# A change to a kernel

A Trainium2 kernel in Tile for eight cores. Each change is traced through the code before it is run; then its result is given, and at the end why.

## The inputs

From the reference program:

~~~python
kernel_name = 'mk_flamingo_gated_d1_seqx_r4_30e847'
~~~

The reference program's inputs, by name, type and shape, before any split over the cores:

~~~text
x: bfloat16 [4, 1024, 256]
ctx_1024: bfloat16 [4, 154, 256]
g_xattn: bfloat16 [1]
g_ffn: bfloat16 [1]
L0_xattn_w_q: bfloat16 [256, 256]
L0_xattn_w_k: bfloat16 [256, 256]
L0_xattn_w_v: bfloat16 [256, 256]
L0_xattn_w_o: bfloat16 [256, 256]
L0_ffn_router_w: bfloat16 [8, 256]
L0_ffn_router_b: bfloat16 [8]
L0_ffn_expert_w: bfloat16 [8, 256, 256]
L0_ffn_expert_b: bfloat16 [8, 256]
~~~

## The kernel

This version passes the check below.

~~~python
import numpy as np
from concourse import mybir, replica_groups as rg
from concourse.libnrt import PhysicalAddress
from concourse.masks import make_identity
import concourse.bass as bass
ET = mybir.EngineType
A = mybir.AluOpType
AF = mybir.ActivationFunctionType
AX = mybir.AxisListType
GROUP = [list(range(8))]
BF = mybir.dt.bfloat16
F32 = mybir.dt.float32
NT = 4
KV = 154
NR = KV - 128
EPS = 1e-5
STAG = 3.0
W = 0.1
def input_shard_spec():
    ab = ("core_a", "core_b")
    return {
        "x": (ab, "hbm", None),
        "ctx_1024": (ab, None, None),
        "L0_ffn_expert_w": (("core_a", "core_b", "hbm"), None, None),
        "L0_ffn_expert_b": (("core_a", "core_b", "hbm"), None),
    }
def _consts():
    p = np.arange(128)
    c = np.zeros((128, 40), np.float32)
    c[:, 0] = (p % 32 == 16) | (p % 32 == 17)
    c[:, 1] = -0.5
    c[:, 2] = EPS
    for j in range(4):
        c[:, 4 + j] = (p // 32 == j)
        c[:, 8 + j] = (p // NR == j)
    for e in range(8):
        c[:, 12 + e] = 2.0 ** (7 - e)
        c[:, 28 + e] = (-1.0) ** (e + 1)
    c[:, 20:24] = EPS
    c[:, 24:28] = -0.5
    return c
class Sched:
    def __init__(self, free, slots):
        self.ops, self.free, self.slots = {}, dict(free), dict(slots)
    def op(self, name, engs, deps=(), takes=None, holds=(), at=0.0, lat=None):
        self.ops[name] = dict(name=name, engs=engs, deps=[d for d in deps if d], takes=takes, holds=list(holds), at=at,
                              idx=len(self.ops), extra=lat or 0.0)
    @staticmethod
    def hop(a, b):
        if a == b:
            return {"PE": 0.0, "DVE": 0.06, "ACT": 0.04, "Pool": 0.1}.get(a, 0.0)
        return 0.2
    def plan(self, w=0.1, bias={}):
        ops = self.ops
        users = {n: [] for n in ops}
        for o in ops.values():
            for d in o["deps"]:
                users[d].append(o["name"])
        tail = {}
        def path(n):
            if n not in tail:
                o = ops[n]
                dur = min(v[0] for v in o["engs"].values()) + o["extra"]
                tail[n] = dur + max([path(u) + 0.15 for u in users[n]], default=0.0)
            return tail[n]
        for n in ops:
            path(n)
        tail = {n: v + bias.get(n, 0.0) for n, v in tail.items()}
        left = {n: sum(1 for u in ops.values() if n in u["holds"]) for n in ops}
        done, busy, order = {}, dict(self.free), []
        slots = {k: [(0.0, i) for i in range(v)] for k, v in self.slots.items()}
        self.slot = {}
        todo = list(ops)
        while todo:
            best = None
            for n in todo:
                o = ops[n]
                if any(d not in done for d in o["deps"]):
                    continue
                if o["takes"] and not slots[o["takes"]]:
                    continue
                ready = o["at"]
                if o["takes"]:
                    ready = max(ready, min(slots[o["takes"]])[0])
                for e, (dur, _) in o["engs"].items():
                    t = max(busy[e], ready)
                    for d in o["deps"]:
                        t = max(t, done[d][1] + self.hop(done[d][0], e) + ops[d]["extra"])
                    key = (t + (dur if len(o["engs"]) > 1 else min(v[0] for v in o["engs"].values())) * 0.5 - w * tail[n], o["idx"])
                    if best is None or key < best[0]:
                        best = (key, n, e, t, dur)
            assert best, sorted(todo)
            _, n, e, t, dur = best
            o = ops[n]
            todo.remove(n)
            busy[e] = t + dur
            done[n] = (e, t + dur)
            if o["takes"]:
                sl = min(slots[o["takes"]])
                self.slot[n] = sl[1]
                slots[o["takes"]].remove(sl)
            for h in o["holds"]:
                left[h] -= 1
                if left[h] == 0:
                    end = max(done[u][1] for u in ops if u in done and h in ops[u]["holds"]) + 0.2
                    slots[ops[h]["takes"]].append((end, self.slot[h]))
            order.append((t, len(order), n, e))
        self.trace = sorted(order)
        self.end = {n: done[n][1] for n in ops}
        return max(done[n][1] + ops[n]["extra"] for n in ops)
    def run(self):
        for t, _, n, e in self.trace:
            self.ops[n]["engs"][e][1]()
def kernel(tc, ins, outs):
    nc = tc.nc
    out = outs[0]
    x_d, ctx_d = ins["x"], ins["ctx_1024"]
    outv = out.rearrange("b s d -> (b s) d").rearrange("(r p t) d -> t p r d", r=8, p=128)
    V, S, G, T = nc.vector, nc.scalar, nc.gpsimd, nc.tensor
    with (
        tc.sbuf_pool(name="w", bufs=1) as wp,
        tc.psum_pool(name="psc", bufs=2) as psc,
        tc.psum_pool(name="pm", bufs=4) as pmp,
        tc.manual_schedule(engines={ET.PE, ET.Activation, ET.DVE, ET.SP, ET.Pool}),
    ):
        def mm(o, l, r, start=True, stop=True, **k):
            return T.matmul(o, l, r, start=start, stop=stop, **k)
        def sb(nm, shape, dt=BF):
            return wp.tile(shape, dt, name=nm)
        def big():
            return psc.tile([128, 2, 512], F32, name="sc")
        def misc(shape, dt=F32):
            return pmp.tile(shape, dt, name="ms")
        ident = sb("ident", [128, 128])
        make_identity(nc, ident[:])
        epsc = sb("epsc", [128, 2], F32)
        mhalf = sb("mhalf", [128, 2], F32)
        G.memset(epsc[:], EPS)
        G.memset(mhalf[:], -0.5)
        x_sb = sb("x_sb", [128, NT, 256])
        xv = x_d[0].rearrange("(p t) d -> p t d", p=128)
        ctx_sb = sb("ctx_sb", [77, 2, 256])
        wraw = {nm: sb(f"w{nm}_raw", [128, 2, 256]) for nm in "kqvo"}
        we_raw = sb("we_raw", [128, 2, 256])
        cst = sb("cst", [128, 40], F32)
        gg = sb("gg", [128, 2])
        rw_sb = sb("rw_sb", [8, 256])
        rb_b = sb("rb_b", [128, 8])
        eb_sb = sb("eb_sb", [128, 2])
        def wsrc(nm):
            return ins[f"L0_xattn_w_{nm}"].rearrange("(c p) d -> p c d", p=128)
        nc.sync.dma_start(out=x_sb[:, 0:2], in_=xv[:, 0:2])
        nc.sync.dma_start(out=ctx_sb[:], in_=ctx_d[0].rearrange("(p j) d -> p j d", j=2))
        nc.sync.dma_start(out=wraw["k"][:], in_=wsrc("k"))
        nc.sync.dma_start(out=wraw["q"][:], in_=wsrc("q"))
        nc.sync.dma_start(out=x_sb[:, 2:4], in_=xv[:, 2:4])
        nc.sync.dma_start(out=wraw["v"][:], in_=wsrc("v"))
        nc.sync.dma_start(out=wraw["o"][:], in_=wsrc("o"))
        nc.sync.dma_start(out=we_raw[:], in_=ins["L0_ffn_expert_w"][0].rearrange("(c p) d -> p c d", p=128))
        nc.sync.dma_start(out=rw_sb[:], in_=ins["L0_ffn_router_w"][:, :])
        nc.sync.dma_start(out=eb_sb[:], in_=ins["L0_ffn_expert_b"][0].rearrange("(c p) -> p c", p=128))
        cst_d = nc.inline_tensor(_consts(), name="cst_masks")
        G.dma_start(out=cst[:], in_=cst_d[:, :])
        G.dma_start(out=gg[:, 0:1], in_=ins["g_xattn"][:].unsqueeze(0).to_broadcast([128, 1]))
        G.dma_start(out=gg[:, 1:2], in_=ins["g_ffn"][:].unsqueeze(0).to_broadcast([128, 1]))
        G.dma_start(out=rb_b[:], in_=ins["L0_ffn_router_b"][:].unsqueeze(0).to_broadcast([128, 8]))
        wT = {nm: sb(f"w{nm}T", [128, 2, 512]) for nm in "qk"}
        wT["v"] = sb("wvT", [128, 2, 256])
        wT["o"] = sb("woT", [128, 2, 256])
        dum = sb("dum", [128, 512])
        V.memset(dum[:], 0.0)
        warm = sb("warm", [128, 1], F32)
        S.activation(warm[:], dum[:, 0:1], AF.Exp)
        V.memset(wT["k"][:], 0.0)
        V.memset(wT["q"][:], 0.0)
        ctxT = sb("ctxT", [128, 2, 128 + 4 * NR])
        vaug = sb("vaug", [128, 16, 17])
        vrem = sb("vrem", [4 * NR, 4, 4, 17])
        V.memset(vaug[:], 1.0)
        kp = sb("kp", [128, 4, KV])
        krem = sb("krem", [128, 4, 4, NR])
        qT = sb("qT", [128, NT, 4, 128])
        tg = sb("tg", [128, 2], F32)
        G_ = [sb(f"G{t}", [128, 20]) for t in range(NT)]
        for t in range(NT):
            V.memset(G_[t][:, 0:1], 0.0)
        rmR = cst[:, 4:8].unsqueeze(1).unsqueeze(3)
        rmB = cst[0:4 * NR, 8:12]
        def transposes(raw, o=None):
            pt = misc([128, 2, 256], BF)
            for dc in range(2):
                for oc in range(2):
                    T.transpose(pt[:, dc, 128 * oc:128 * oc + 128], raw[:, oc, 128 * dc:128 * dc + 128], ident[:])
            return pt
        def hpad(nm):
            return wT[nm][:].rearrange("p c (g w) -> p (c g) w", w=32)[:, :, 0:16]
        wz = misc([128, 512])
        for _ in range(5):
            mm(wz[:], dum[:, 0:128], dum[:])
        P = [sb(f"P{t}", [128, 20, 128]) for t in range(NT)]
        On = [sb(f"On{t}", [128, 16, 16]) for t in range(NT)]
        OT = [sb(f"OT{t}", [128, 2, 128]) for t in range(NT)]
        x1b = [sb(f"x1b{t}", [128, 256]) for t in range(NT)]
        x1T = [sb(f"x1T{t}", [128, 2, 128]) for t in range(NT)]
        xm = [sb(f"xm{t}", [128, 4, 2, 128]) for t in range(NT)]
        mB = [sb(f"mB{t}", [128, 5, 128]) for t in range(NT)]
        yy = [sb(f"y{t}", [128, 256], F32) for t in range(NT)]
        yz = [sb(f"yz{t}", [128, 256], F32) for t in range(NT)]
        sm = [sb(f"sm{t}", [128, 96], F32) for t in range(NT)]
        land = [sb(f"land{t}", [128, 8, 256]) for t in range(NT)]
        weT = sb("weT_all", [128, 8, 512])
        weT_own = sb("weT_own", [128, 2, 256])
        rwT = sb("rwT", [128, 2, 8])
        mv = sb("mv1", [128, NT, 2], F32)
        rstd1 = sb("rstd1", [128, NT], F32)
        ve1 = sb("ve1", [128, NT], F32)
        st1 = sb("st1", [128, NT, 6], F32)
        xn = [sb(f"xn{t}", [128, 256]) for t in range(NT)]
        xnT = [sb(f"xnT{t}", [128, 2, 128]) for t in range(NT)]
        wsum = sb("wsum", [128, 4], F32)
        V.memset(wsum[:], 0.0)
        wec = sb("wec", [128, 2, 256])
        rwc = sb("rwc", [8, 256])
        with tc.collective(replica_groups=GROUP, shared_outs=[weT[:]] + [l[:] for l in land], sems=1 + NT) as cc:
            q = Sched({"PE": 2.4, "ACT": 1.5, "DVE": 2.1, "Pool": 3.0}, {"ms": 4, "sc": 2})
            H = {}
            def copy(dst, src, n, f32, scale=None):
                def act():
                    if scale is None:
                        S.copy(dst(), src())
                    else:
                        S.activation(dst(), src(), AF.Copy, scale=scale)
                def dve():
                    if scale is None:
                        V.tensor_copy(dst(), src())
                    else:
                        V.tensor_scalar(out=dst(), in0=src(), scalar1=scale, scalar2=None, op0=A.mult)
                return {"ACT": (0.05 + n / 1200, act), "DVE": (0.065 + n / (960 if f32 or scale is not None else 1920), dve)}
            def evac(name, src, dst, view, n, f32, deps=(), only=None, scale=None):
                e = copy(dst, view, n, f32, scale)
                if only:
                    e = {only: e[only]}
                q.op(name, e, [src, *deps], holds=[src])
            def p_ctr():
                H["ctr"] = pt = misc([128, 2, 2, 80], BF)
                for j in range(2):
                    for c in range(2):
                        T.transpose(pt[:, c, j, 0:77], ctx_sb[:, j, 128 * c:128 * c + 128], ident[:77, :77])
            q.op("ctr", {"PE": (0.35, p_ctr)}, takes="ms", at=2.7)
            evac("ctxT", "ctr", lambda: ctxT[:, :, 0:KV].rearrange("p c (j s) -> p c j s", j=2),
                 lambda: H["ctr"][:, :, :, 0:77], 308, False)
            def wtr(nm, raw, at, deps=()):
                def f():
                    H[nm + "tr"] = transposes(raw)
                q.op(nm + "tr", {"PE": (0.4, f)}, deps, takes="ms", at=at)
            wtr("k", wraw["k"], 3.1)
            wtr("q", wraw["q"], 3.5)
            wtr("v", wraw["v"], 4.4)
            wtr("o", wraw["o"], 4.8)
            for nm in "kq":
                evac(f"w{nm}T", nm + "tr", lambda nm=nm: hpad(nm),
                     lambda nm=nm: H[nm + "tr"][:].rearrange("p c (g w) -> p (c g) w", w=16), 512, False)
            evac("wvT", "vtr", lambda: wT["v"][:], lambda: H["vtr"][:], 512, False)
            q.op("tg", {"ACT": (0.1, lambda: S.activation(tg[:], gg[:], AF.Tanh))}, at=5.2)
            evac("woT", "otr", lambda: wT["o"][:], lambda: H["otr"][:], 512, False, deps=["tg"], scale=tg[:, 0:1])
            def p_kmm():
                H["kmm"] = kps = big()
                for c in range(4):
                    for dc in range(2):
                        mm(kps[:, c // 2, 256 * (c % 2):256 * (c % 2) + KV], wT["k"][:, dc, 128 * c:128 * c + 128],
                           ctxT[:, dc, 0:KV], start=dc == 0, stop=dc == 1)
            q.op("kmm", {"PE": (0.7, p_kmm)}, ["wkT", "ctxT"], takes="sc")
            q.op("kp", {"ACT": (0.66, lambda: S.activation(
                kp[:], H["kmm"][:].rearrange("p b (c k) -> p (b c) k", c=2)[:, :, 0:KV], AF.Identity, bias=cst[:, 0:1]))},
                ["kmm"], holds=["kmm"])
            def p_crep():
                for j in range(1, 4):
                    G.tensor_copy(ctxT[:, :, 128 + NR * j:128 + NR * j + NR], ctxT[:, :, 128:KV])
            q.op("crep", {"Pool": (0.5, p_crep)}, ["ctxT"])
            q.op("krem", {"Pool": (0.84, lambda: G.tensor_tensor(
                out=krem[:], in0=kp[:, :, 128:KV].unsqueeze(2).to_broadcast([128, 4, 4, NR]),
                in1=rmR.to_broadcast([128, 4, 4, NR]), op=A.mult))}, ["kp"])
            q.op("vrem1", {"Pool": (0.14, lambda: G.tensor_copy(
                vrem[:, :, :, 16], rmB.unsqueeze(1).to_broadcast([4 * NR, 4, 4])))}, at=4.0)
            def p_vmm():
                H["vmm"] = vps = misc([128, 256])
                for dc in range(2):
                    mm(vps[:], ctxT[:, dc, 0:128], wT["v"][:, dc, :], start=dc == 0, stop=dc == 1)
            def p_rmm():
                H["rmm"] = vrp = misc([4 * NR, 256])
                for dc in range(2):
                    mm(vrp[:], ctxT[:, dc, 128:128 + 4 * NR], wT["v"][:, dc, :], start=dc == 0, stop=dc == 1)
            q.op("vmm", {"PE": (0.3, p_vmm)}, ["wvT", "ctxT"], takes="ms")
            evac("vaug", "vmm", lambda: vaug[:, :, 0:16], lambda: H["vmm"][:].rearrange("p (h d) -> p h d", h=16), 256, True)
            q.op("rmm", {"PE": (0.3, p_rmm)}, ["wvT", "crep"], takes="ms")
            q.op("vrem", {"DVE": (0.335, lambda: V.tensor_tensor(
                out=vrem[:, :, :, 0:16], in0=H["rmm"][:].rearrange("p (u j d) -> p u j d", u=4, j=4),
                in1=rmB.unsqueeze(1).unsqueeze(3).to_broadcast([4 * NR, 4, 4, 16]), op=A.mult))}, ["rmm"], holds=["rmm"])
            def p_wsum():
                V.reduce_sum(out=wsum[:, 0:2], in_=we_raw[:], axis=AX.X)
            wj = sb("wj", [128, 256])
            def a_wsum():
                for o in range(2):
                    S.activation(wj[:], we_raw[:, o], AF.Copy, accum_out=wsum[:, o:o + 1])
            q.op("wsum", {"DVE": (0.6, p_wsum), "ACT": (0.85, a_wsum)}, at=5.3)
            q.op("wsum2", {"DVE": (0.33, lambda: V.reduce_sum(out=wsum[0:8, 2:3], in_=rw_sb[:], axis=AX.X)),
                           "ACT": (0.42, lambda: S.activation(wj[0:8], rw_sb[:], AF.Copy, accum_out=wsum[0:8, 2:3]))}, at=5.4)
            q.op("wsum3", {"DVE": (0.07, lambda: V.tensor_scalar(
                out=wsum[:, 0:3], in0=wsum[:, 0:3], scalar1=1.0 / 256, scalar2=None, op0=A.mult))}, ["wsum", "wsum2"])
            q.op("wsum4", {"DVE": (0.07, lambda: V.scalar_tensor_tensor(
                out=wsum[:, 0:2], in0=eb_sb[:], scalar=-1.0 / 256, in1=wsum[:, 0:2], op0=A.mult, op1=A.add))}, ["wsum3"])
            q.op("wec", {"Pool": (1.0, lambda: G.tensor_tensor(
                out=wec[:], in0=we_raw[:], in1=wsum[:, 0:2].unsqueeze(2).to_broadcast([128, 2, 256]), op=A.subtract))}, ["wsum4"])
            q.op("rwc", {"Pool": (0.57, lambda: G.tensor_tensor(
                out=rwc[:], in0=rw_sb[:], in1=wsum[0:8, 2:3].to_broadcast([8, 256]), op=A.subtract))}, ["wsum3"])
            wtr("e", wec, 0.0, ["wec"])
            evac("weT", "etr", lambda: weT_own[:], lambda: H["etr"][:], 512, False)
            inc = []
            def p_bc():
                inc.append(cc.remote_dma_broadcast_einops(weT[:], weT_own[:].rearrange("p c o -> p (c o)"),
                                                          remote_sem=cc.sems[0], repeat="R p f -> S p R f"))
            q.op("bc", {"Pool": (0.1, p_bc)}, ["weT"], lat=3.5)
            q.op("bcw", {"Pool": (0.05, lambda: cc.wait_inc(cc.sems[0], inc[0], acquire=[weT[:]]))}, ["bc"])
            def p_rtr():
                H["rtr"] = pt = misc([128, 2, 8], BF)
                for dc in range(2):
                    T.transpose(pt[:, dc, :], rwc[:, 128 * dc:128 * dc + 128], ident[:8, :8])
            q.op("rtr", {"PE": (0.1, p_rtr)}, ["rwc"], takes="ms")
            evac("rwT", "rtr", lambda: rwT[:], lambda: H["rtr"][:], 16, False)
            for t in range(NT):
                q.op(f"st{t}", {"DVE": (0.335, lambda t=t: V.bn_stats(st1[:, t], x_sb[:, t, :]))}, at=2.4 if t < 2 else 4.0)
                q.op(f"ag{t}", {"DVE": (0.08, lambda t=t: V.bn_aggr(mv[:, t, :], st1[:, t]))}, [f"st{t}"])
            def p_rs(a, n):
                s_ = slice(a, a + n)
                G.tensor_tensor(out=ve1[:, s_], in0=mv[:, s_, 1], in1=epsc[:, 0:n], op=A.add)
                G.tensor_tensor(out=rstd1[:, s_], in0=ve1[:, s_], in1=mhalf[:, 0:n], op=A.pow)
            q.op("rs0", {"Pool": (0.75, lambda: p_rs(0, 1))}, ["ag0"])
            q.op("rs1", {"Pool": (0.75, lambda: p_rs(1, 1))}, ["ag1"])
            q.op("rs2", {"Pool": (0.9, lambda: p_rs(2, 2))}, ["ag2", "ag3"])
            for t in range(NT):
                def p_xn(t, e):
                    e.tensor_scalar(out=xn[t][:], in0=x_sb[:, t, :], scalar1=mv[:, t, 0:1], scalar2=rstd1[:, t:t + 1],
                                    op0=A.subtract, op1=A.mult)
                q.op(f"xn{t}", {"DVE": (0.256, lambda t=t: p_xn(t, V)), "Pool": (1.19, lambda t=t: p_xn(t, G))},
                     [f"rs{min(t, 2)}"])
                def p_xtr(t=t):
                    H[f"xtr{t}"] = pt = misc([128, 2, 128], BF)
                    for dc in range(2):
                        T.transpose(pt[:, dc, :], xn[t][:, 128 * dc:128 * dc + 128], ident[:])
                q.op(f"xtr{t}", {"PE": (0.2, p_xtr)}, [f"xn{t}"], takes="ms")
                evac(f"xnT{t}", f"xtr{t}", lambda t=t: xnT[t][:], lambda t=t: H[f"xtr{t}"][:], 256, False)
                def p_q(t=t):
                    H[f"q{t}"] = qp = misc([128, 4, 128])
                    for c in range(4):
                        for dc in range(2):
                            mm(qp[:, c, :], wT["q"][:, dc, 128 * c:128 * c + 128], xnT[t][:, dc, :], start=dc == 0, stop=dc == 1)
                q.op(f"q{t}", {"PE": (0.55, p_q)}, [f"xnT{t}", "wqT"], takes="ms")
                evac(f"qT{t}", f"q{t}", lambda t=t: qT[:, t], lambda t=t: H[f"q{t}"][:], 512, True)
            def p_s(t, i):
                H[f"s{t}{i}"] = sc = big()
                scv = sc[:].rearrange("p b (u n) -> p b u n", u=4)
                for c in range(4):
                    if i < 2:
                        for b in range(2):
                            r = 2 * i + b
                            mm(scv[:, b, c, :], kp[32 * r:32 * r + 32, c, 0:128], qT[32 * r:32 * r + 32, t, c, :])
                    else:
                        mm(scv[0:4 * NR, 0, c, :], krem[:, c], qT[:, t, c, :])
            def p_e(t, i):
                sc = H[f"s{t}{i}"]
                if i < 2:
                    S.activation(P[t][:, 8 * i:8 * i + 8, :], sc[:].rearrange("p b (u n) -> p (b u) n", u=4), AF.Exp, scale=0.25)
                else:
                    S.activation(P[t][0:4 * NR, 16:20, :], sc[0:4 * NR, 0].rearrange("p (u n) -> p u n", u=4), AF.Exp, scale=0.25)
            def p_pv(t):
                H[f"pv{t}"] = O = misc([128, 16, 17])
                k = 0
                for r in range(4):
                    for c in range(4):
                        mm(O[:, 4 * c + r, :], P[t][:, 4 * r + c, :], vaug[:, 4 * c + r, :], start=k == 0, stop=False,
                           skip_group_check=True)
                        k += 1
                for c in range(4):
                    mm(O[:, 4 * c:4 * c + 4, :], P[t][0:4 * NR, 16 + c, :], vrem[:, c], start=False, stop=c == 3,
                       skip_group_check=True)
            def p_otr(t):
                H[f"ot{t}"] = pt = misc([128, 2, 128], BF)
                Onf = On[t][:].rearrange("p h d -> p (h d)")
                for dc in range(2):
                    T.transpose(pt[:, dc, :], Onf[:, 128 * dc:128 * dc + 128], ident[:])
            def p_wo(t):
                H[f"x1{t}"] = xp = misc([128, 256])
                mm(xp[:], ident[:], x_sb[:, t, :], start=True, stop=False)
                for dc in range(2):
                    mm(xp[:], OT[t][:, dc, :], wT["o"][:, dc, :], start=False, stop=dc == 1)
            def p_tx(t):
                H[f"tx{t}"] = pt = misc([128, 2, 128], BF)
                for dc in range(2):
                    T.transpose(pt[:, dc, :], x1b[t][:, 128 * dc:128 * dc + 128], ident[:])
            def p_lr(t):
                H[f"lr{t}"] = lp = misc([128, 8])
                for dc in range(2):
                    mm(lp[:], x1T[t][:, dc, :], rwT[:, dc, :], start=dc == 0, stop=dc == 1)
            def p_mask(t):
                H[f"mp{t}"] = mp = misc([128, 5, 128], BF)
                for j in range(5):
                    T.transpose(mp[:, j, :], G_[t][:, 12 + j:13 + j].to_broadcast([128, 128]), ident[:])
            def p_z(t, j):
                if j == 0:
                    H[f"z{t}"] = misc([128, 2, 256])
                Z = H[f"z{t}"]
                for dc in range(2):
                    mm(Z[:], xm[t][:, j, dc, :], weT[:, 2 * j:2 * j + 2, 256 * dc:256 * dc + 256],
                       start=(j == 0 and dc == 0), stop=(j == 3 and dc == 1))
            for t in range(NT):
                m = sm[t]
                D = cst[:, 12:20]
                def p_rstd(m=m):
                    G.tensor_tensor(out=m[:, 24:25], in0=m[:, 23:24], in1=epsc[:, 0:1], op=A.add)
                    G.tensor_tensor(out=m[:, 25:26], in0=m[:, 24:25], in1=mhalf[:, 0:1], op=A.pow)
                def p_std(t=t, m=m):
                    G.tensor_tensor(out=m[:, 26:27], in0=m[:, 24:25], in1=m[:, 25:26], op=A.mult)
                    G.tensor_tensor(out=G_[t][:, 16:17], in0=m[:, 26:27], in1=m[:, 22:23], op=A.subtract)
                    G.tensor_tensor(out=m[:, 27:28], in0=m[:, 25:26], in1=tg[:, 1:2], op=A.mult)
                def p_sel(m=m):
                    G.tensor_tensor(out=m[:, 32:33], in0=m[:, 27:28], in1=m[:, 36:37], op=A.mult)
                    G.tensor_tensor(out=m[:, 34:35], in0=m[:, 32:33], in1=m[:, 33:34], op=A.mult)
                    G.tensor_tensor(out=m[:, 35:36], in0=m[:, 32:33], in1=m[:, 34:35], op=A.subtract)
                for i in range(3):
                    q.op(f"s{t}{i}", {"PE": (0.3, lambda t=t, i=i: p_s(t, i))}, [f"qT{t}", "kp" if i < 2 else "krem"], takes="sc")
                    q.op(f"e{t}{i}", {"ACT": ((0.904, 0.904, 0.478)[i], lambda t=t, i=i: p_e(t, i))}, [f"s{t}{i}"], holds=[f"s{t}{i}"])
                q.op(f"pv{t}", {"PE": (0.62, lambda t=t: p_pv(t))}, [f"e{t}{i}" for i in range(3)] + ["vaug", "vrem", "vrem1"], takes="ms")
                q.op(f"rc{t}", {"DVE": (0.165, lambda t=t, m=m: V.reciprocal(m[:, 0:16], H[f"pv{t}"][:, :, 16]))}, [f"pv{t}"], holds=[f"pv{t}"])
                q.op(f"on{t}", {"DVE": (0.335, lambda t=t, m=m: V.tensor_tensor(
                    out=On[t][:], in0=H[f"pv{t}"][:, :, 0:16], in1=m[:, 0:16].unsqueeze(2).to_broadcast([128, 16, 16]),
                    op=A.mult))}, [f"rc{t}"], holds=[f"pv{t}"])
                q.op(f"ot{t}", {"PE": (0.2, lambda t=t: p_otr(t))}, [f"on{t}"], takes="ms")
                evac(f"OT{t}", f"ot{t}", lambda t=t: OT[t][:], lambda t=t: H[f"ot{t}"][:], 256, False)
                q.op(f"x1{t}", {"PE": (0.42, lambda t=t: p_wo(t))}, [f"OT{t}", "woT"], takes="ms")
                evac(f"x1b{t}", f"x1{t}", lambda t=t: x1b[t][:], lambda t=t: H[f"x1{t}"][:], 256, True, only="ACT")
                q.op(f"bn{t}", {"DVE": (0.335, lambda t=t, m=m: V.bn_stats(m[:, 16:22], x1b[t][:]))}, [f"x1b{t}"])
                q.op(f"ba{t}", {"DVE": (0.08, lambda m=m: V.bn_aggr(m[:, 22:24], m[:, 16:22]))}, [f"bn{t}"])
                q.op(f"rstd{t}", {"Pool": (0.75, p_rstd)}, [f"ba{t}"])
                q.op(f"std{t}", {"Pool": (0.45, p_std)}, [f"rstd{t}", "tg"])
                q.op(f"tx{t}", {"PE": (0.2, lambda t=t: p_tx(t))}, [f"x1b{t}"], takes="ms")
                evac(f"x1T{t}", f"tx{t}", lambda t=t: x1T[t][:], lambda t=t: H[f"tx{t}"][:], 256, False)
                q.op(f"lr{t}", {"PE": (0.06, lambda t=t: p_lr(t))}, [f"x1T{t}", "rwT"], takes="ms")
                q.op(f"lg{t}", {"DVE": (0.14, lambda t=t, m=m: V.scalar_tensor_tensor(
                    out=m[:, 40:48], in0=H[f"lr{t}"][:], scalar=m[:, 25:26], in1=rb_b[:], op0=A.mult, op1=A.add))},
                    [f"lr{t}", f"rstd{t}"], holds=[f"lr{t}"])
                q.op(f"mx{t}", {"DVE": (0.08, lambda m=m: V.reduce_max(out=m[:, 28:29], in_=m[:, 40:48], axis=AX.X))}, [f"lg{t}"])
                q.op(f"s8{t}", {"DVE": (0.14, lambda m=m, D=D: V.scalar_tensor_tensor(
                    out=m[:, 48:56], in0=m[:, 40:48], scalar=m[:, 28:29], in1=D, op0=A.is_equal, op1=A.mult,
                    accum_out=m[:, 29:30]))}, [f"mx{t}"])
                q.op(f"G{t}", {"DVE": (0.13, lambda t=t, m=m, D=D: V.tensor_scalar(
                    out=G_[t][:, 1:9], in0=D, scalar1=m[:, 29:30], scalar2=None, op0=A.is_le))}, [f"s8{t}"])
                q.op(f"o4{t}", {"DVE": (0.08, lambda t=t: V.tensor_tensor(
                    out=G_[t][:, 12:16], in0=G_[t][:, 2:10:2], in1=G_[t][:, 0:8:2], op=A.subtract))}, [f"G{t}"])
                q.op(f"b1{t}", {"DVE": (0.14, lambda m=m, D=D: V.scalar_tensor_tensor(
                    out=m[:, 72:80], in0=D, scalar=m[:, 29:30], in1=cst[:, 28:36], op0=A.is_le, op1=A.mult,
                    accum_out=m[:, 33:34]))}, [f"s8{t}"])
                q.op(f"dd{t}", {"Pool": (0.15, lambda m=m: G.tensor_tensor(
                    out=m[:, 56:64], in0=m[:, 40:48], in1=m[:, 28:29].to_broadcast([128, 8]), op=A.subtract))}, [f"mx{t}"])
                q.op(f"ex{t}", {"ACT": (0.2, lambda m=m: S.activation(
                    m[:, 64:72], m[:, 56:64], AF.Exp, accum_out=m[:, 31:32]))}, [f"dd{t}"])
                q.op(f"rp{t}", {"DVE": (0.075, lambda m=m: V.reciprocal(m[:, 36:37], m[:, 31:32]))}, [f"ex{t}"])
                q.op(f"sel{t}", {"Pool": (0.5, p_sel)}, [f"rp{t}", f"b1{t}", f"std{t}"])
                q.op(f"mp{t}", {"PE": (0.35, lambda t=t: p_mask(t))}, [f"o4{t}", f"std{t}"], takes="ms")
                evac(f"mB{t}", f"mp{t}", lambda t=t: mB[t][:], lambda t=t: H[f"mp{t}"][:], 640, False)
                q.op(f"xc{t}", {"DVE": (0.2, lambda t=t: V.tensor_tensor(
                    out=x1T[t][:], in0=x1T[t][:], in1=mB[t][:, 4:5, :].to_broadcast([128, 2, 128]), op=A.add))},
                    [f"mB{t}", f"x1T{t}", f"lr{t}"])
                q.op(f"xm{t}", {"DVE": (0.6, lambda t=t: V.tensor_tensor(
                    out=xm[t][:], in0=x1T[t][:].unsqueeze(1).to_broadcast([128, 4, 2, 128]),
                    in1=mB[t][:, 0:4].unsqueeze(2).to_broadcast([128, 4, 2, 128]), op=A.mult))}, [f"xc{t}"])
                for j in range(4):
                    q.op(f"z{t}" if j == 0 else f"z{t}_{j}", {"PE": (0.53, lambda t=t, j=j: p_z(t, j))},
                         [f"xm{t}", "bcw"] if j == 0 else [f"z{t}" if j == 1 else f"z{t}_{j - 1}"],
                         takes="ms" if j == 0 else None)
                fin = dict(lat=4.0 + STAG * (NT - 1 - t))
                if t < NT - 1:
                    q.op(f"y{t}", {"ACT": (0.264, lambda t=t, m=m: S.activation(
                        yy[t][:], H[f"z{t}"][:, 0, :], AF.Copy, scale=m[:, 35:36]))}, [f"z{t}_3", f"sel{t}"], holds=[f"z{t}"])
                    q.op(f"y1{t}", {"DVE": (0.4, lambda t=t, m=m: V.scalar_tensor_tensor(
                        out=yz[t][:], in0=H[f"z{t}"][:, 1, :], scalar=m[:, 34:35], in1=x1b[t][:], op0=A.mult, op1=A.add))},
                        [f"y{t}"], holds=[f"z{t}"])
                    q.op(f"o{t}", {"Pool": (0.6, lambda t=t: G.tensor_tensor(
                        out=land[t][:, 0, :], in0=yz[t][:], in1=yy[t][:], op=A.add))}, [f"y1{t}"], **fin)
                else:
                    q.op(f"y{t}", {"DVE": (0.4, lambda t=t, m=m: V.scalar_tensor_tensor(
                        out=yy[t][:], in0=H[f"z{t}"][:, 0, :], scalar=m[:, 35:36], in1=x1b[t][:], op0=A.mult, op1=A.add))},
                        [f"z{t}_3", f"sel{t}"], holds=[f"z{t}"])
                    q.op(f"o{t}", {"DVE": (0.4, lambda t=t, m=m: V.scalar_tensor_tensor(
                        out=land[t][:, 0, :], in0=H[f"z{t}"][:, 1, :], scalar=m[:, 34:35], in1=yy[t][:], op0=A.mult,
                        op1=A.add))}, [f"y{t}"], holds=[f"z{t}"], **fin)
            q.plan(W)
            q.run()
            for arm in tc.SwitchCoreId([ET.Pool, ET.SP], n=128):
                r = arm.logical % 8
                phys0 = rg.logical_to_physical_core_id(arm.logical - r, 0)
                dst = PhysicalAddress.from_phys(phys0)
                if r != 0:
                    mask_ = rg.get_dma_mask_from_physical(int(arm), phys0)
                    for t in range(NT):
                        cc.remote_dma(land[t][:, r, :], land[t][:, 0, :], remote_sem=cc.sems[1 + t], pid=dst.pnc,
                                      routing_id=dst.rid, dma_engine_mask=mask_)
                else:
                    cc.wait_entry_barrier(synchronizes=[])
                    tot = 0
                    for q in range(1, 8):
                        ph = rg.logical_to_physical_core_id(arm.logical + q, 0)
                        tot += bin(rg.get_dma_mask_from_physical(ph, phys0)).count("1")
                    for t in range(NT):
                        cc.wait_inc(cc.sems[1 + t], tot, acquire=[land[t][:]])
                        nc.sync.dma_start(out=outv[t], in_=land[t][:])
~~~

## The check

Each version is built for the chip and then run in the instruction-level simulator with its race detector on. The run must end, and the outputs must be finite and agree with the reference within bounds. A version can fail by a data race, a semaphore race, a deadlock, NaN or inf, wrong values, a read of memory that it has not written, or a refusal by the build. The simulator fills memory that was never written with NaN and refuses most reads of bytes that still belong to an earlier tile. Tile gives a tile its slot at its first write; tiles of one tag take their slots in the order in which the code first writes them, while other ready work may be reordered; a deadlock over slots is found when the kernel is built.

## Change 1, to the kernel above

~~~diff
--- before.py
+++ after.py
@@ -208,6 +208,7 @@
         yz = [sb(f"yz{t}", [128, 256], F32) for t in range(NT)]
         sm = [sb(f"sm{t}", [128, 96], F32) for t in range(NT)]
         land = [sb(f"land{t}", [128, 8, 256]) for t in range(NT)]
+        fin = [sb(f"fin{t}", [128, 256]) for t in range(NT - 1)]
         weT = sb("weT_all", [128, 8, 512])
         weT_own = sb("weT_own", [128, 2, 256])
         rwT = sb("rwT", [128, 2, 8])
@@ -222,7 +223,7 @@
         wec = sb("wec", [128, 2, 256])
         rwc = sb("rwc", [8, 256])
         with tc.collective(replica_groups=GROUP, shared_outs=[weT[:]] + [l[:] for l in land], sems=1 + NT) as cc:
-            q = Sched({"PE": 2.4, "ACT": 1.5, "DVE": 2.1, "Pool": 3.0}, {"ms": 4, "sc": 2})
+            q = Sched({"PE": 2.4, "ACT": 1.5, "DVE": 2.1, "Pool": 3.0, "SP": 0.0}, {"ms": 4, "sc": 2})
             H = {}
             def copy(dst, src, n, f32, scale=None):
                 def act():
@@ -315,7 +316,7 @@
                 out=rwc[:], in0=rw_sb[:], in1=wsum[0:8, 2:3].to_broadcast([8, 256]), op=A.subtract))}, ["wsum3"])
             wtr("e", wec, 0.0, ["wec"])
             evac("weT", "etr", lambda: weT_own[:], lambda: H["etr"][:], 512, False)
-            inc = []
+            inc, incs = [], []
             def p_bc():
                 inc.append(cc.remote_dma_broadcast_einops(weT[:], weT_own[:].rearrange("p c o -> p (c o)"),
                                                           remote_sem=cc.sems[0], repeat="R p f -> S p R f"))
@@ -477,7 +478,6 @@
                     q.op(f"z{t}" if j == 0 else f"z{t}_{j}", {"PE": (0.53, lambda t=t, j=j: p_z(t, j))},
                          [f"xm{t}", "bcw"] if j == 0 else [f"z{t}" if j == 1 else f"z{t}_{j - 1}"],
                          takes="ms" if j == 0 else None)
-                fin = dict(lat=4.0 + STAG * (NT - 1 - t))
                 if t < NT - 1:
                     q.op(f"y{t}", {"ACT": (0.264, lambda t=t, m=m: S.activation(
                         yy[t][:], H[f"z{t}"][:, 0, :], AF.Copy, scale=m[:, 35:36]))}, [f"z{t}_3", f"sel{t}"], holds=[f"z{t}"])
@@ -485,31 +485,39 @@
                         out=yz[t][:], in0=H[f"z{t}"][:, 1, :], scalar=m[:, 34:35], in1=x1b[t][:], op0=A.mult, op1=A.add))},
                         [f"y{t}"], holds=[f"z{t}"])
                     q.op(f"o{t}", {"Pool": (0.6, lambda t=t: G.tensor_tensor(
-                        out=land[t][:, 0, :], in0=yz[t][:], in1=yy[t][:], op=A.add))}, [f"y1{t}"], **fin)
+                        out=fin[t][:], in0=yz[t][:], in1=yy[t][:], op=A.add))}, [f"y1{t}"])
+                    q.op(f"send{t}", {"Pool": (0.1, lambda t=t: incs.append(cc.remote_dma_broadcast_einops(
+                        land[t][:], fin[t][:], remote_sem=cc.sems[1 + t], repeat="R p f -> S p R f")))}, [f"o{t}"], lat=2.6)
                 else:
                     q.op(f"y{t}", {"DVE": (0.4, lambda t=t, m=m: V.scalar_tensor_tensor(
                         out=yy[t][:], in0=H[f"z{t}"][:, 0, :], scalar=m[:, 35:36], in1=x1b[t][:], op0=A.mult, op1=A.add))},
                         [f"z{t}_3", f"sel{t}"], holds=[f"z{t}"])
                     q.op(f"o{t}", {"DVE": (0.4, lambda t=t, m=m: V.scalar_tensor_tensor(
                         out=land[t][:, 0, :], in0=H[f"z{t}"][:, 1, :], scalar=m[:, 34:35], in1=yy[t][:], op0=A.mult,
-                        op1=A.add))}, [f"y{t}"], holds=[f"z{t}"], **fin)
+                        op1=A.add))}, [f"y{t}"], holds=[f"z{t}"])
+            def nothing():
+                pass
+            q.op("send3", {"Pool": (0.8, nothing)}, ["o3", "send2"] + [f"sel{t}" for t in range(NT)], lat=1.3)
+            for t in range(NT):
+                q.op(f"store{t}", {"SP": (1.5, nothing)}, [f"send{t}"] + ([f"store{t - 1}"] if t else []))
             q.plan(W)
             q.run()
+            last = NT - 1
             for arm in tc.SwitchCoreId([ET.Pool, ET.SP], n=128):
                 r = arm.logical % 8
                 phys0 = rg.logical_to_physical_core_id(arm.logical - r, 0)
                 dst = PhysicalAddress.from_phys(phys0)
                 if r != 0:
-                    mask_ = rg.get_dma_mask_from_physical(int(arm), phys0)
-                    for t in range(NT):
-                        cc.remote_dma(land[t][:, r, :], land[t][:, 0, :], remote_sem=cc.sems[1 + t], pid=dst.pnc,
-                                      routing_id=dst.rid, dma_engine_mask=mask_)
+                    cc.remote_dma(land[last][:, r, :], land[last][:, 0, :], remote_sem=cc.sems[NT], pid=dst.pnc,
+                                  routing_id=dst.rid, dma_engine_mask=rg.get_dma_mask_from_physical(int(arm), phys0))
                 else:
+                    for t in range(last):
+                        cc.wait_inc(cc.sems[1 + t], incs[t], acquire=[land[t][:]])
+                        nc.sync.dma_start(out=outv[t], in_=land[t][:])
+                    tot = 0
+                    for j in range(1, 8):
+                        ph = rg.logical_to_physical_core_id(arm.logical + j, 0)
+                        tot += bin(rg.get_dma_mask_from_physical(ph, phys0)).count("1")
                     cc.wait_entry_barrier(synchronizes=[])
-                    tot = 0
-                    for q in range(1, 8):
-                        ph = rg.logical_to_physical_core_id(arm.logical + q, 0)
-                        tot += bin(rg.get_dma_mask_from_physical(ph, phys0)).count("1")
-                    for t in range(NT):
-                        cc.wait_inc(cc.sems[1 + t], tot, acquire=[land[t][:]])
-                        nc.sync.dma_start(out=outv[t], in_=land[t][:])
+                    cc.wait_inc(cc.sems[NT], tot, acquire=[land[last][:]])
+                    nc.sync.dma_start(out=outv[last], in_=land[last][:])
~~~

### Trace

1. The hunks, in order.
- `fin = [sb(f"fin{t}", [128, 256]) ...]`: three new bf16 tiles, 512 bytes per partition each, pool `w`, distinct tags.
- `Sched({... "SP": 0.0}, ...)`: a fifth planner engine.
- `inc, incs = [], []`: a second Python list.
- The dict `fin = dict(lat=...)` is removed.
- For t = 0..2, `o{t}` writes `fin[t]` instead of `land[t][:, 0, :]`, and a new `send{t}` broadcasts `fin[t]` into `land[t]` with `cc.sems[1 + t]`.
- `o3` loses its `**fin`. Planner-only ops `send3` and `store0..3` are added.
- Arms: r != 0 sends only `land[3]`. r = 0 waits on sems 1..3 with `incs[t]`, stores, then does the entry barrier, the wait on `sems[4]` and the last store.

2. Does the name `fin` still collide? The old dict was bound inside the tile loop and would have overwritten the list before the lambdas ran. The diff deletes `fin = dict(...)` and both `**fin` uses, so `lambda t=t: ... fin[t]` finds the list. The list has indices 0..2, and the branch `if t < NT - 1` uses exactly these.

3. Does the planner accept the new ops? `busy` is built from `free`, which now has "SP". `hop("SP", "SP")` gives `.get(a, 0.0)`, 0.0. `send3` names `o3`, `send2` and `sel0..sel3`, all created earlier. `store0` depends on `send0`, and `store1` on `send1` and `store0`. No cycle exists, and `users[d]` has a key for every name. `run` calls `nothing`, which emits no instruction.

4. Is `incs[t]` the count for tile t? `send0`, `send1`, `send2` have no edge to each other, so append order follows the planned time. Each call has the same shapes, group and repeat, so the printed arguments give no reason for different counts. All three are appended by `q.run()` before the arms read them. A permutation would therefore be harmless as far as these lines show.

5. Are the shapes right? The passing broadcast takes `weT` [128, 8, 512] from a [128, 512] source with `"R p f -> S p R f"`. The new one takes `land[t]` [128, 8, 256] from `fin[t]` [128, 256]. The pattern gives p = 128, R = 8, f = 256. Both are bf16. Slot R is the sender's rank, as `weT[:, 2 * j:2 * j + 2]` already assumes for expert order; the old gather used `r = arm.logical % 8`, and `outv[t]` is [p, r, d] with the same r. On values this agrees.

6. Are the operands written first? `fin[t]` is written by the `G.tensor_tensor` of `o{t}`: two SBUF fp32 inputs and a bf16 SBUF output, legal on Pool. `send{t}` reads that tile, and nothing later writes it. On the root, `land[t]` for t < 3 is filled in all eight slots, slot 0 included, by the broadcast, since S covers the group. `land[3][:, 0, :]` is still written by DVE `o3` on every core, and slots 1..7 on the root by the seven remote DMAs. No slot that is stored is unwritten.

7. Does the root order its stores? `cc.wait_inc(cc.sems[1 + t], incs[t], acquire=[land[t][:]])` precedes `nc.sync.dma_start(out=outv[t], in_=land[t][:])`. The Trainium skill's DMA page says that data has landed only when the full increment has arrived; `incs[t]` is the full count returned by the send. For the last tile `tot` sums mask bits over j = 1..7, as before, on `sems[4]`. The variable renamed from `q` to `j` changes nothing.

8. Can the queues lock? On Pool, `bcw` waits for the weights of every core. Each core's `bc` needs no other core's weights. The sends come after tile results, which need `bcw`. The root's waits come after its own sends, and the other cores send without waiting for the root's stores. No cycle is seen. The moved `wait_entry_barrier` now follows three waits, all satisfied by sends already issued in common code, so the move closes no loop.

9. What do the other seven cores do with sems 1..3? The broadcast goes to every S, so on each of cores 1..7 the semaphores `cc.sems[1]`, `[2]`, `[3]` are also raised, and `land[0..2]` written, by all senders. The waits: `bcw` covers `sems[0]` on every core. The only `cc.wait_inc` calls on `sems[1 + t]` are in the `else` arm, r == 0. The arm r != 0 holds one `cc.remote_dma` and no wait.

10. Was that so before? In the old code remote DMAs on sems 1..4 went only to `pid=dst.pnc`, the root. Cores 1..7 received no increment on these semaphores, so the absence of waits left nothing pending. Now, in a middle trip, core 5, t = 1: increments arrive on `sems[2]` from every sender, and core 5 leaves the `with tc.collective(...)` block with none awaited.

11. Does anything else on core 5 order these arrivals? The remaining operations there are its own `land[3]` send and local work. The send to the root has its completion at the root. Core 7 may still be sending `fin[2]` to core 5 while core 5 ends the block. No acquire of `land[0..2]` exists on core 5 either, so the remote writes are not ordered with the end of those tiles. Whatever recycles these five semaphores at the end of the block is then unordered with up to three streams of incoming increments.

12. Could the block's exit supply a barrier? What closing the collective does is not printed. The root's `cc.wait_entry_barrier(synchronizes=[])` synchronizes no tile, yet the code still makes it; this suggests that an arm must consume arriving increments for itself. That is a hint and not proof.

13. Secondary places. Space grows by 1.5 KiB per partition. PSUM use does not change: `z{t}` is still held by `y{t}` and `y1{t}`. Pool neighbours `o{t}` and `send{t}` are a compute op and a DMA reading its result; the tracked tile `fin[t]` orders them.

14. Weighing. Values, shapes, counts on the root and slots close. The open fault is that the broadcasts of tiles 0..2 raise semaphores on seven cores that have no wait for them, on every schedule. Met first is an increment not ordered with any wait or with the clear at the block's end; an unordered write to `land[0..2]` there ranks behind. The forecast is a semaphore race, with a pass possible if the unseen exit orders the arrivals.

Verdict before the run: it fails with a semaphore race (chance of passing: 36 in 100).

### Result

The version failed with a semaphore race.

~~~text
concourse.bass_interp.WorkerRaceCondition: Worker process crashed during simulation: 2 (exit code 1), 3 (exit code 1), 4 (exit code 1), 5 (exit code 1), 6 (exit code 1), 7 (exit code 1), 8 (exit code 1)
Worker 2 raised bass_rust.SemaphoreRace: SP (I-3556) waits for semaphore $102 collective_1_88 >= 16, which counts Pool (I-1659) (incremented it to 18), but core 1 (I-778), which incremented it to 2, is not ordered after it: on hardware it may land before the wait and be what the wait sees instead.
(The other workers' errors are in this exception's `raised`, and on stderr.)
~~~

## Trying a fix

Step 9 found this: cores other than the root have no `cc.wait_inc` for `sems[1..3]`. The join pads their missing 16, so Pool (I-1659) makes 2 into 18. SP's `>= 16` counts that padding, and core 1's unannounced 2 is unordered. Every core must announce `incs[t]`, before the switch.

~~~diff
--- before.py
+++ after.py
@@ -504,4 +504,6 @@
             q.run()
             last = NT - 1
+            for t in range(last):
+                cc.wait_inc(cc.sems[1 + t], incs[t], acquire=[land[t][:]])
             for arm in tc.SwitchCoreId([ET.Pool, ET.SP], n=128):
                 r = arm.logical % 8
@@ -513,5 +515,4 @@
                 else:
                     for t in range(last):
-                        cc.wait_inc(cc.sems[1 + t], incs[t], acquire=[land[t][:]])
                         nc.sync.dma_start(out=outv[t], in_=land[t][:])
                     tot = 0
~~~

With the waits in common code, all eight cores announce 16 on each of the three semaphores, which is the eight senders' 2 each, so the join has nothing to pad there. The root's stores still wait through `acquire`, and the other cores wait at the kernel's end. The waits hold no engine, so no new deadlock is expected. `sems[4]` is still padded, as it was in the passing kernel. The remaining risk is a fault in the final gather that this one hid. Chance of passing: 86 in 100.

The patched version passed the check.

The run confirms that announcing the count on every core clears the report; it was not run on a chip. It did not test the hunks apart, nor the padding as such. The patch cures the fault: at the end the seven cores wait for the peers' increments. It gives up nothing of the broadcast. "Every core must announce `incs[t]`, before the switch" is too strong: declaring it in both arms is another place to mend.

## Why change 1 failed

By the tools' rules, a count announced in one arm is padded in the others at the join, and padding orders no peer's increment. Before the change the peers raised these semaphores at the root alone.

On a chip, the root still waits for the full 16 before each store of `land[0..2]`, and the other cores never read `land[0..2]` after the pushes.

The trace in hindsight. Steps 9 and 10 decided it. The hint in step 12 is false: that "an arm must consume arriving increments for itself" is wrong, since `cc.wait_inc` by default executes nothing and the declaration before the switch passed. Step 11's "unordered with up to three streams", placed at the block's end, is unsupported: the report concerns an SP wait for 16. Step 14's "clear at the block's end" is likewise a guess. Step 8 treats declarations as Pool waits, both in "On Pool, `bcw` waits" and in "now follows three waits"; they hold no engine. Step 10's "received no increment" holds for the peers' increments only, since the join padded these semaphores there before the change too. Step 14 goes too far in "no wait for them": the reported SP wait runs on such a core, but it counts the Pool increment and not the peers'. The patched version still has `land[0..2]` written on the seven cores, now acquired there. Steps 11 and 12 rested on what the end of the block does, which is not printed.

To carry over. When a gather to one core becomes a broadcast to all, check that every receiving core announces the count with `cc.wait_inc`, and not only in an arm that one core takes.
